# Second-layer PSUM layout: a three-deep ring for the count-building matmuls, with the windowed-sum and placement outputs moved into one bank

A Trainium2 kernel in raw Bass, reviewed for correctness before it was run.

## The reference

~~~python
import numpy as np
import jax
import jax.numpy as jnp
def _softmax(x, axis=-1):
    return jax.nn.softmax(x, axis=axis)
def _gelu(x):
    return jax.nn.gelu(x, approximate=True)
def _silu(x):
    return jax.nn.silu(x)
def _sigmoid(x):
    return jax.nn.sigmoid(x)
def _layernorm(x, axis=-1, eps=1e-05):
    m = jnp.mean(x, axis=axis, keepdims=True)
    v = jnp.var(x, axis=axis, keepdims=True)
    return (x - m) / jnp.sqrt(v + eps)
def _scatter_add(tgt, idx, src, axis=0):
    return tgt.at[idx].add(src)
def _segment_sum(src, seg, n):
    return jax.ops.segment_sum(src, seg, n)
kernel_name = 'mk_gnn_resnorm_d2_gnn_r8_ac1039'
def setup_inputs(seed: int=0):
    np.random.seed(seed)
    _w = jnp.asarray
    def _rec_inputs():
        import jax
        import jax.numpy as jnp
        _gk = jax.random.key(seed)
        x = -0.0009044 + 1 * jax.random.normal(jax.random.fold_in(_gk, 1), (12500, 32), jnp.float32)
        src = jax.random.randint(jax.random.fold_in(_gk, 2), (400000,), 0, 12500, jnp.int32)
        dst = jax.random.randint(jax.random.fold_in(_gk, 3), (400000,), 0, 12500, jnp.int32)
        _o = jnp.argsort(dst, stable=True)
        src = src[_o]
        dst = dst[_o]
        edge_attr_32 = -9.77346e-05 + 0.999888 * jax.random.normal(jax.random.fold_in(_gk, 12), (400000, 32), jnp.float32)
        return (x, src, dst, edge_attr_32)
    x, src, dst, edge_attr_32 = _rec_inputs()
    def _L0_gnn_setup():
        import jax, jax.numpy as jnp
        import numpy as np
        N_NODES = 6250
        N_EDGES = 200000
        D_FEAT = 32
        key = jax.random.key(seed)
        k1, k2, k3, k4 = jax.random.split(key, 4)
        node_feat = jax.random.normal(k1, (N_NODES, D_FEAT), dtype=jnp.float32)
        edge_feat = jax.random.normal(k2, (N_EDGES, D_FEAT), dtype=jnp.float32)
        eps = jnp.zeros((1,), dtype=jnp.float32)
        src = jax.random.randint(k3, (N_EDGES,), 0, N_NODES, dtype=jnp.int64)
        dst = jax.random.randint(k4, (N_EDGES,), 0, N_NODES, dtype=jnp.int64)
        return {'node_feat': node_feat, 'edge_feat': edge_feat, 'eps': eps, 'src': src, 'dst': dst}
    _L0_gnn_all = _L0_gnn_setup()
    _L0_gnn_in = {k: v for k, v in _L0_gnn_all.items() if k in ('eps',)}
    del _L0_gnn_all
    def _L1_gnn_setup():
        import jax, jax.numpy as jnp
        import numpy as np
        N_NODES = 12500
        key = jax.random.key(seed)
        k1, k2, k3 = jax.random.split(key, 3)
        node_f = jax.random.normal(k1, (N_NODES, 32), dtype=jnp.float32)
        src = jax.random.randint(k2, (200000,), 0, N_NODES, dtype=jnp.int64)
        dst = jax.random.randint(k3, (200000,), 0, N_NODES, dtype=jnp.int64)
        return {'node_f': node_f, 'src': src, 'dst': dst}
    _L1_gnn_all = _L1_gnn_setup()
    _L1_gnn_in = {k: v for k, v in _L1_gnn_all.items() if k in ()}
    del _L1_gnn_all
    return {'x': x, 'src': src, 'dst': dst, 'edge_attr_32': edge_attr_32, 'L0_gnn_eps': _L0_gnn_in['eps']}
def reference(x, src, dst, edge_attr_32, L0_gnn_eps):
    import jax
    import jax.numpy as jnp
    def _L0_gnn_ref(node_feat, edge_feat, eps, src, dst):
        import jax, jax.numpy as jnp
        import numpy as np
        N_NODES = 6250
        N_EDGES = 200000
        D_FEAT = 32
        m = jax.nn.relu(node_feat[src] + edge_feat)
        neigh = jax.ops.segment_sum(m, dst, num_segments=node_feat.shape[0])
        return (1.0 + eps[0]) * node_feat + neigh
    def _L1_gnn_ref(node_f, src, dst):
        import jax, jax.numpy as jnp
        import numpy as np
        N_NODES = 12500
        n = node_f.shape[0]
        ones = jnp.ones(src.shape[0], dtype=node_f.dtype)
        out_deg = jnp.clip(jax.ops.segment_sum(ones, src, num_segments=n), 1.0)
        in_deg = jnp.clip(jax.ops.segment_sum(ones, dst, num_segments=n), 1.0)
        x = node_f * jax.lax.rsqrt(out_deg)[:, None]
        agg = jax.ops.segment_sum(x[src], dst, num_segments=n)
        return agg * jax.lax.rsqrt(in_deg)[:, None]
    x = _layernorm(x + _L0_gnn_ref(x, edge_attr_32, L0_gnn_eps, src, dst), axis=-1)
    x = _layernorm(x + _L1_gnn_ref(x, src, dst), axis=-1)
    return x
_drawn_inputs = setup_inputs
def setup_inputs(seed=0):
    import zlib
    import numpy as np
    out = dict(_drawn_inputs(seed))
    spreads = {}
    factors = {}
    for name, (base, spread) in spreads.items():
        noise = np.random.default_rng([zlib.crc32(name.encode()), seed]).standard_normal(out[name].shape)
        drawn = base * np.exp(spread * noise) if base else spread * noise
        out[name] = jnp.asarray(drawn.astype(out[name].dtype))
    for name, factor in factors.items():
        out[name] = (out[name] * factor).astype(out[name].dtype)
    return out
~~~

## The kernel before

This version passed the check below.

Parts that the change does not touch are left out, as marked.

~~~python
import concourse.bass as bass
from concourse import mybir
from contextlib import ExitStack
F32, BF16, F16, I32, U32 = mybir.dt.float32, mybir.dt.bfloat16, mybir.dt.float16, mybir.dt.int32, mybir.dt.uint32
ALU = mybir.AluOpType
ACT = mybir.ActivationFunctionType
AX = mybir.AxisListType
P = 128
PARTS = 3
SPAN = 7
LN_EPS = 1e-5
ROUND = 12582912.0
def build(nc, x, src, dst, edge, eps, out, table, x1):
    N, D = x.shape
    E = src.shape[0]
    J = 25
    GE = P * J
    G = E // GE
    W = P
    C = -(-N // P)
    DE = D + 1
    D3 = PARTS * D
    TAIL = N - (P - 1) * C
    JG = 16
    NG = 3 * J
    NC = G - NG * JG // J
    CE0 = NG * JG * P
    KEYS = C * SPAN
    HK = KEYS // 2
    CH = 5
    HT = [13, J - 13]
    HS = [n * SPAN for n in HT]
    assert G * GE == E and G % 2 == 1 and NC <= P and C % 2 == 0 and CE0 + NC * GE == E and CE0 % GE == 0
    assert 0 < TAIL <= C and HK <= 512 and max(HS) <= P and J % CH == 0 and J - 1 <= C
    with ExitStack() as ctx:
        def allocators(stack):
            return (lambda name, shape, dt=F32: stack.enter_context(nc.sbuf_tensor(name, shape, dt)),
                    lambda name: stack.enter_context(nc.psum_tensor(name, [P, 512], F32)))
        sb, pb = allocators(ctx)
        def sem(name):
            return ctx.enter_context(nc.semaphore(name))
# ... lines 42 to 48 left out
        ident = sb("ident", [P, P])
        fold = sb("fold", [D3, D])
        ones = sb("ones", [P, 1])
        zero_bf = sb("zero_bf", [P, P], BF16)
        eps_t = sb("eps_t", [P, 1])
        ln_eps = sb("ln_eps", [P, 1])
        acc = sb("acc", [D3, P * C + W])
        r_out = sb("r_out", [P, C])
        r_in = sb("r_in", [P, C])
        x_parts = sb("x_parts", [P, C, D3], BF16)
        hi_all = sb("hi_all", [P, J, NC])
        key_all = sb("key_all", [P, J, NC])
# ... lines 61 to 78 left out
        class Tally:
            def __init__(self, s):
                self.s, self.n = s, 0
            def __call__(self, ins):
                ins.then_inc(self.s, 1)
                self.n += 1
                return self.n
        V, A, PE = Tally(s_v), Tally(s_a), Tally(s_pe)
        def last_dim(ap, n):
            return ap.unsqueeze(2).to_broadcast([ap.shape[0], ap.shape[1], n])
        def tiles_of(ap, n):
            return ap.unsqueeze(1).to_broadcast([P, n, P])
        def load_indices(sp, g, n, src_d, dst_d, base_d, s):
            e0, ne = g * (n * P), n * P
            sp.dma_start(src_d, src[bass.ds(e0, ne)].rearrange("(p j) -> p j", p=P)).then_inc(s, 16)
            sp.dma_start(dst_d, dst[bass.ds(e0, ne)].rearrange("(p j) -> p j", p=P)).then_inc(s, 16)
            if base_d is not None:
                sp.dma_start(base_d, dst[bass.ds(e0, 1)].unsqueeze(0).to_broadcast([P, 1])).then_inc(s, 16)
        def load_edges(sp, g, edge_d, s):
# ... lines 98 to 100 left out
        def gathers(gp, n, nodes, rows_d, src_d, s):
            for j in range(n):
# ... lines 103 to 105 left out
                ).then_inc(s, 16)
        first_layer = ctx.enter_context(ExitStack())
        x_0 = first_layer.enter_context(nc.sbuf_tensor("x_0", [P, C, D], F32))
        with nc.Block() as block:
# ... lines 110 to 114 left out
            def _(ve):
# ... lines 116 to 121 left out
                V(ve.tensor_copy(col[:, :], col_i[:, :]))
                for q, m in enumerate((D, SPAN)):
                    n = V(ve.tensor_scalar(high[:, q:q + 1], col_i[:, :], 0.5 - m / 2, 1.0 / m, ALU.add, ALU.mult))
                ve.wait_ge(s_v, n)
                n = V(ve.tensor_scalar(high[:, :], high[:, :], ROUND, ROUND, ALU.add, ALU.subtract))
                V(ve.tensor_scalar(ident[:, :], iota[:, :], col[:, 0:1], None, ALU.is_equal))
                ve.wait_ge(s_v, n)
                for q, m in enumerate((D, SPAN)):
                    n = V(ve.scalar_tensor_tensor(low[:, q:q + 1], high[:, q:q + 1], -float(m), col[:, :], ALU.mult, ALU.add))
                ve.wait_ge(s_v, n)
                V(ve.tensor_scalar(fold[:, :], iota[0:D3, 0:D], low[0:D3, 0:1], None, ALU.is_equal))
        n_const = V.n
        def layer_0():
# ... lines 135 to 140 left out
            with ExitStack() as own:
                sb, pb = allocators(own)
                src_t = sb("src_t", [P, 2, J], I32)
                dst_t = sb("dst_t", [P, 2, J], I32)
# ... lines 145 to 152 left out
                dst_hot = sb("dst_hot", [P, J, W])
                hi_hot = sb("hi_hot", [P, J, P], BF16)
                lo_hot = sb("lo_hot", [P, J, C], BF16)
                c_dst = sb("c_dst", [NC, J, P], I32)
# ... lines 157 to 165 left out
                bad = sb("bad", [NC, 1])
                agg = pb("agg")[0:DE, 0:W]
                turn = [pb(f"turn{k}") for k in range(2)]
                misc = pb("misc")
                VG = 10
                TB = 512 // NC
                ROUNDS = [(what, t, min(TB, J - t)) for what in range(2) for t in range(0, J, TB)]
                def prepare_dve(ve):
# ... lines 174 to 182 left out
                    after(ve.scalar_tensor_tensor(c_key, c_hi[:, :, :], -float(C), c_src[:, :, :], ALU.mult, ALU.add))
                    after(ve.scalar_tensor_tensor(c_key, c_key, float(SPAN), c_rel[:, :, :], ALU.mult, ALU.add))
                    n_keys = V.n
                    ve.wait_ge(s_const, 4)
# ... lines 187 to 192 left out
                    after(ve.tensor_reduce(most[:, 1:2], c_rel[:, :, :], AX.XY, ALU.min))
                    after(ve.tensor_scalar(bad[:, :], most[:, 0:1], float(SPAN - 1), None, ALU.is_gt))
                    after(ve.scalar_tensor_tensor(bad[:, :], most[:, 1:2], 0.0, bad[:, :], ALU.is_lt, ALU.add))
                    n_bad = V.n
# ... lines 197 to 199 left out
                    V(ve.tensor_scalar(lost1[:, :], misc[0:1, 2 * NC:2 * NC + 1], 0.0, None, ALU.is_gt))
                    return n_keys, n_pick, n_bad
                def prepare_pe(te):
                    te.wait_ge(s_v, n_keys)
                    for k, (what, t, m) in enumerate(ROUNDS):
                        if k >= 2:
                            te.wait_ge(s_a, k - 1)
                        for q in range(m):
                            turned = (c_hi[:, :, :], c_key)[what][:, t + q, :]
                            last = te.transpose(turn[k % 2][:, q * NC:(q + 1) * NC], turned, ident[0:NC, 0:NC])
                        PE(last)
                    te.wait_ge(s_v, n_bad)
                    for h in range(2):
                        te.matmul(misc[0:HS[h], h * NC:(h + 1) * NC], pick[:, h, 0:HS[h]], first[:, :], start=True, stop=True)
                    PE(te.matmul(misc[0:1, 2 * NC:2 * NC + 1], bad[:, :], ones[0:NC, :], start=True, stop=True))
                with nc.Block() as block:
                    @block.vector
                    def _(ve):
# ... lines 218 to 220 left out
                        def step(i, slot, g):
# ... lines 222 to 229 left out
                            ve.scalar_tensor_tensor(s_lo[:, :], s_hi[:, :], -float(C), src_t[:, slot, :], ALU.mult, ALU.add).then_inc(s_v, 1)
                            ve.tensor_tensor(hi_hot[:, :, :], tiles_of(iota[:, :], J), last_dim(s_hi[:, :], P), ALU.is_equal).then_inc(s_v, 1)
                            ve.wait_ge(s_v, v + 4)
                            ve.tensor_tensor(lo_hot[:, :, :], tiles_of(iota[:, :], J)[:, :, 0:C], last_dim(s_lo[:, :], C), ALU.is_equal).then_inc(s_v, 1)
# ... lines 234 to 237 left out
                            window = acc[0:DE, bass.ds(base, W)]
                            ve.tensor_tensor(window, window, agg[:, :], ALU.add).then_inc(s_v, 1)
                            ve.tensor_reduce(counted[D:DE, bass.ds(g, 1)], agg[D:DE, :], AX.X, ALU.add).then_inc(s_v, 1)
                        both(ve, step)
                    @block.sync
# ... lines 243 to 265 left out
                    def _(gp):
                        for h in range(2):
                            gp.iota(pick_i[:, h, :], [[1, max(HT)], [0, SPAN]], base=h * HT[0], channel_multiplier=0).then_inc(s_const, 1)
                        def step(i, slot, g):
                            gp.wait_ge(s_in[slot], (i + 1) * 64)
# ... lines 271 to 281 left out
                            sc.activation(msg[:, :, 0:D], edge_t[:, slot, :, :], ACT.Relu).then_inc(s_a, 1)
                        both(sc, step)
                    @block.tensor
                    def _(te):
                        te.wait_ge(s_v, n_const)
                        te.matmul(hist[:, :], zero_bf[:, :], zero_bf[:, 0:C], start=True, stop=False)
                        prepare_pe(te)
                        def step(i, slot, g):
                            te.wait_ge(s_v, g * VG + (v0 + 6))
                            for j in range(J):
                                te.matmul(hist[:, :], hi_hot[:, j, :], lo_hot[:, j, :], start=False, stop=False)
                            te.wait_ge(s_a, g + (len(ROUNDS) + 1))
                            for j in range(J):
                                last = te.matmul(agg[:, :], msg[:, j, :], dst_hot[:, j, :], start=(j == 0), stop=(j == J - 1))
                            last.then_inc(s_agg, 1)
                        both(te, step)
                        PE(te.matmul(hist[:, :], zero_bf[:, :], zero_bf[:, 0:C], start=False, stop=True))
                V.n += VG * G
                A.n += G
                with nc.Block() as block:
                    @block.vector
                    def _(ve):
                        ve.wait_ge(s_v, V.n)
                        n = V(ve.tensor_reduce(count[D:DE, :], counted[D:DE, :], AX.X, ALU.add))
                        ve.wait_ge(s_v, n)
                        V(ve.tensor_scalar(lost[D:DE, :], count[D:DE, :], float(E), None, ALU.not_equal))
                general_sums(0, x[:, :], J, DE, (src_t, dst_t, rows, rel, dst_hot, agg), edge_t, msg)
        n_keys = n_bad = v0 = 0
        def layer_1():
            LAST = max(NC + 1, NG)
            pairs = min(NC, NG) // 2 - 1
            def each(engine, step, last):
                step(0, 0, 0)
                step(1, 1, 0)
                with engine.Fori(0, pairs) as i:
                    for slot in range(2):
                        step(i * 2 + (2 + slot), slot, i + 1)
                for k in range(2 + 2 * pairs, last + 1):
                    step(k, k % 2, k // 2)
            def within(k, lo, hi):
                return not isinstance(k, int) or lo <= k <= hi
            with ExitStack() as own:
                sb, pb = allocators(own)
                src_t = sb("src_1", [P, 2, JG], I32)
                dst_t = sb("dst_1", [P, 2, JG], I32)
                base_t = sb("base_1", [P, 2, 1], I32)
                rows = sb("rows_1", [P, 2, JG, D3], BF16)
                rel = sb("rel_1", [P, JG])
                dst_hot = sb("dst_hot_1", [P, JG, W], BF16)
                reach = sb("reach", [P, 2, NG])
                ends = sb("ends", [P, 2])
                outside = sb("outside", [P, 1])
                hi_g = sb("hi_g", [P, 2, J])
                key_g = sb("key_g", [P, 2, J])
                hi_hot = sb("hi_hot_1", [P, 2, CH, P], BF16)
                key_hot = sb("key_hot", [P, 2, CH, KEYS], BF16)
                counts = sb("counts", [P, 2, C, J * SPAN], BF16)
                prod = sb("prod", [D3, J * SPAN])
                slots = sb("slots", [max(HS), 2, D])
                place_hot = sb("place_hot", [max(HS), 2, W])
                built = [own.enter_context(nc.psum_tensor(f"built{k}", [P, 2, 512], F32)) for k in range(2)]
                applied = pb("applied")[0:D3, 0:J * SPAN]
                agg = pb("agg_1")[0:D3, 0:W]
                small = pb("small")
                slot_ps = small[0:max(HS), 0:2 * D]
                put = small[0:D, 2 * D:2 * D + W]
                key_iota = sb("key_iota", [P, KEYS], F16)[:, :]
                l_in = [sem(f"l_in{k}") for k in range(2)]
                l_rows = [sem(f"l_rows{k}") for k in range(2)]
                l_hot = sem("l_hot")
                l_rel = sem("l_rel")
                l_keys = sem("l_keys")
                l_chunk = sem("l_chunk")
                l_place = sem("l_place")
                l_added = sem("l_added")
                l_moved = sem("l_moved")
                l_sum = sem("l_sum")
                l_built = sem("l_built")
                l_applied = sem("l_applied")
                l_slot = sem("l_slot")
                l_put = sem("l_put")
                l_counts = sem("l_counts")
                l_reach = sem("l_reach")
                l_prod = sem("l_prod")
                l_iota = sem("l_iota")
                iota_k = dst_hot[:, :, :].rearrange("p j w -> p (j w)")[:, 0:2 * KEYS].bitcast(I32)
                def counts_of(slot, t):
                    return (counts[:, slot, :, t * SPAN:(t + 1) * SPAN].rearrange("p (h c) d -> p h c d", h=2),
                            built[(slot + t) % 2][:, :, 0:HK].rearrange("p h (c d) -> p h c d", d=SPAN))
                with nc.Block() as block:
                    @block.sync
                    def _(sp):
                        def step(g, slot, use):
                            if within(g, 2, NG):
                                sp.wait_ge(l_rows[slot], use * (16 * JG))
                                sp.wait_ge(l_hot, g - 1)
                            load_indices(sp, g, JG, src_t[:, slot, :], dst_t[:, slot, :], base_t[:, slot, :], l_in[slot])
                        each(sp, step, NG - 1)
                    @block.gpsimd
                    def _(gp):
                        gp.iota(iota_k, [[1, KEYS]], base=0, channel_multiplier=0).then_inc(l_iota, 1)
                        def step(g, slot, use):
                            gp.wait_ge(l_in[slot], (use + 1) * 48)
                            gp.sem_inc(s_mark, 1)
                            if within(g, 2, NG):
                                gp.wait_ge(l_sum, g - 1)
                                gp.sem_inc(s_mark, 1)
                            gathers(gp, JG, table[:, :], rows[:, slot, :, :], src_t[:, slot, :], l_rows[slot])
                        each(gp, step, NG - 1)
                    @block.vector
                    def _(ve):
                        ve.wait_ge(l_iota, 1)
                        ve.tensor_copy(key_iota, iota_k).then_inc(l_iota, 1)
                        ve.wait_ge(l_iota, 2)
                        ve.sem_inc(l_moved, 1)
                        def step(k, slot, use):
                            hot = within(k, 0, NG - 1)
                            adding = within(k, 1, NG)
                            building = within(k, 0, NC - 1)
                            placing = within(k, 2, NC + 1)
                            HJ = JG // 2
                            def dst_hots(j0, j1):
                                return ve.tensor_tensor(dst_hot[:, j0:j1, :], tiles_of(iota_b[:, :], j1 - j0),
                                                        last_dim(rel[:, j0:j1], W), ALU.is_equal)
                            def chunk(q):
                                if not building:
                                    return
                                r = (slot + q) % 2
                                if not (isinstance(k, int) and k * J + q * CH < 2 * CH):
                                    ve.wait_ge(l_built, k * J + (q * CH - CH))
                                ve.tensor_tensor(hi_hot[:, r, :, :], tiles_of(iota_b[:, :], CH), last_dim(hi_g[:, slot, q * CH:(q + 1) * CH], P), ALU.is_equal)
                                for t in range(CH):
                                    last = ve.tensor_scalar(key_hot[:, r, t, :], key_iota, key_g[:, slot, q * CH + t:q * CH + t + 1], None, ALU.is_equal)
                                last.then_inc(l_chunk, 1)
                            if building:
                                ve.tensor_copy(hi_g[:, slot, :], hi_all[:, :, bass.ds(k, 1)].squeeze(2)).then_inc(l_keys, 1)
                                ve.tensor_copy(key_g[:, slot, :], key_all[:, :, bass.ds(k, 1)].squeeze(2)).then_inc(l_keys, 1)
                                ve.wait_ge(l_keys, k * 2 + 2)
                            chunk(0)
                            if hot:
                                if within(k, 1, NG - 1):
                                    ve.wait_ge(l_hot, k)
                                ve.wait_ge(l_in[slot], (use + 1) * 48)
                                ve.tensor_scalar(rel[:, :], dst_t[:, slot, :], base_t[:, slot, 0:1], None, ALU.subtract).then_inc(l_rel, 1)
                            if adding:
                                base = ve.value_load(first_g[0:1, bass.ds(k - 1, 1)], min_val=0, max_val=N - 1)
                                ve.wait_ge(l_sum, k)
                                if within(k, 2, NG):
                                    ve.wait_ge(l_moved, k - 1)
                                window = acc[:, bass.ds(base, W)]
                                ve.tensor_tensor(window, window, agg[:, :], ALU.add).then_inc(l_added, 1)
                            if hot:
                                ve.wait_ge(l_rel, k + 1)
                                ve.tensor_reduce(reach[:, 0:1, bass.ds(k, 1)].squeeze(2), rel[:, :], AX.X, ALU.max).then_inc(l_reach, 1)
                                ve.tensor_reduce(reach[:, 1:2, bass.ds(k, 1)].squeeze(2), rel[:, :], AX.X, ALU.min).then_inc(l_reach, 1)
                            chunk(1)
                            if hot:
                                dst_hots(0, HJ)
                            chunk(2)
                            if placing:
                                for h in range(2):
                                    ve.tensor_scalar(place_hot[0:HS[h], h, :], iota[0:HS[h], :], place[0:HS[h], h, bass.ds(k - 2, 1)], None, ALU.is_equal)
                                ve.wait_ge(l_slot, k - 1)
                                for h in range(2):
                                    last = ve.tensor_copy(slots[0:HS[h], h, :], slot_ps[0:HS[h], h * D:(h + 1) * D])
                                last.then_inc(l_place, 1)
                            chunk(3)
                            if hot:
                                dst_hots(HJ, JG).then_inc(l_hot, 1)
                            chunk(4)
                            if placing:
                                first = ve.value_load(first_i[0:1, bass.ds(k - 2, 1)], min_val=0, max_val=N - 1)
                                ve.wait_ge(l_put, k - 1)
                                ve.wait_ge(l_added, k if within(k, 2, NG) else NG)
                                window = acc[0:D, bass.ds(first, W)]
                                ve.tensor_tensor(window, window, put, ALU.add).then_inc(l_moved, 1)
                        each(ve, step, LAST)
                    @block.scalar
                    def _(sc):
                        def step(k, slot, use):
                            if within(k, 0, NC - 1):
                                for t in range(J):
                                    if t == 0 and within(k, 2, NC - 1):
                                        sc.wait_ge(l_applied, k - 1)
                                    sc.wait_ge(l_built, k * J + (t + 1))
                                    sc.activation(*counts_of(slot, t), ACT.Copy).then_inc(l_counts, 1)
                            if within(k, 1, NC):
                                sc.wait_ge(l_applied, k)
                                if within(k, 2, NC):
                                    sc.wait_ge(l_slot, k - 1)
                                sc.activation(prod[:, :], applied[:, :], ACT.Copy).then_inc(l_prod, 1)
                        each(sc, step, LAST)
                    @block.tensor
                    def _(te):
                        def step(k, slot, use):
                            other = 1 - slot
                            other_use = use + slot
                            gathered = within(k, 1, NG)
                            building = within(k, 0, NC - 1)
                            applying = within(k, 1, NC)
                            placing = within(k, 2, NC + 1)
                            for t in range(J):
                                if building:
                                    r = (slot + t // CH) % 2
                                    if t % CH == 0:
                                        te.wait_ge(l_chunk, k * (J // CH) + (t // CH + 1))
                                    if not (isinstance(k, int) and k * J + t < 2):
                                        te.wait_ge(l_counts, k * J + (t - 1))
                                    for h in range(2):
                                        last = te.matmul(built[(slot + t) % 2][:, h, 0:HK], hi_hot[:, r, t % CH, :],
                                                         key_hot[:, r, t % CH, h * HK:(h + 1) * HK], start=True, stop=True)
                                    last.then_inc(l_built, 1)
                                if gathered and t == 0:
                                    te.wait_ge(l_rows[other], other_use * (16 * JG))
                                    te.wait_ge(l_hot, k)
                                    if within(k, 2, NG):
                                        te.wait_ge(l_added, k - 1)
                                    for j in range(JG):
                                        last = te.matmul(agg[:, :], rows[:, other, j, :], dst_hot[:, j, :], start=(j == 0), stop=(j == JG - 1))
                                    last.then_inc(l_sum, 1)
                                if applying and t > 0:
                                    if t == 1:
                                        te.wait_ge(l_counts, k * J)
                                        if within(k, 2, NC):
                                            te.wait_ge(l_prod, k - 1)
                                    for c in range(C * (t - 1) // (J - 1), C * t // (J - 1)):
                                        last = te.matmul(applied[:, :], x_parts[:, c, :], counts[:, other, c, :], start=(c == 0), stop=(c == C - 1))
                                    if t == J - 1:
                                        last.then_inc(l_applied, 1)
                                if placing and t == 4:
                                    te.wait_ge(l_prod, k - 1)
                                    te.wait_ge(l_moved, k - 1)
                                    for h in range(2):
                                        last = te.matmul(slot_ps[0:HS[h], h * D:(h + 1) * D], prod[:, h * HS[0]:h * HS[0] + HS[h]],
                                                         fold[:, :], start=True, stop=True)
                                    last.then_inc(l_slot, 1)
                                if placing and t == 18:
                                    te.wait_ge(l_place, k - 1)
                                    for h in range(2):
                                        last = te.matmul(put, slots[0:HS[h], h, :], place_hot[0:HS[h], h, :], start=(h == 0), stop=(h == 1))
                                    last.then_inc(l_put, 1)
                        each(te, step, LAST)
                with nc.Block() as block:
                    @block.vector
                    def _(ve):
                        ve.wait_ge(l_reach, 2 * NG)
                        V(ve.tensor_reduce(ends[:, 0:1], reach[:, 0, :], AX.X, ALU.max))
                        ve.wait_ge(s_v, V(ve.tensor_reduce(ends[:, 1:2], reach[:, 1, :], AX.X, ALU.min)))
                        ve.wait_ge(s_v, V(ve.tensor_scalar(outside[:, :], ends[:, 0:1], float(W - 1), None, ALU.is_gt)))
                        V(ve.scalar_tensor_tensor(outside[:, :], ends[:, 1:2], 0.0, outside[:, :], ALU.is_lt, ALU.add))
                        ve.wait_ge(s_pe, PE.n + 1)
                        V(ve.scalar_tensor_tensor(lost1[:, :], small[0:1, 0:1], 0.0, lost1[:, :], ALU.is_gt, ALU.max))
                    @block.tensor
                    def _(te):
                        te.wait_ge(s_v, V.n - 1)
                        PE(te.matmul(small[0:1, 0:1], outside[:, :], ones[:, :], start=True, stop=True))
                general_sums(1, table[:, :], CH, D3, (src_t, dst_t, rows, rel, dst_hot, agg), None, None)
        def general_sums(layer, nodes, n, M, buffers, edge_t, msg):
            groups = E // (n * P)
            assert groups * n * P == E
            src_t, dst_t, rows, rel, dst_hot, agg = buffers
            v0 = V.n
            g_in, g_rows, g_v, g_a, g_pe = (sem(f"g_{what}{layer}") for what in ("in", "rows", "v", "a", "pe"))
            B = 2 if layer == 0 else 1
            IN = 48 if layer == 0 else 32
            VT = B + 3 * C
            with nc.Block() as block:
                def when_lost(engine):
                    engine.wait_ge(s_v, v0)
                    said = engine.value_load(lost[D:DE, 0:1], min_val=0, max_val=1)
                    if layer == 1:
                        said = said + engine.value_load(lost1[:, :], min_val=0, max_val=1)
                    return engine.If(said > 0)
                @block.sync
                def _(sp):
# ... lines 557 to 570 left out
                def _(ve):
                    with when_lost(ve):
                        ve.memset(acc[:, :], 0.0).then_inc(g_v, 1)
                        with ve.Fori(0, groups) as g:
# ... lines 575 to 580 left out
                            with ve.Fori(0, C) as w:
# ... lines 582 to 587 left out
                                window = acc[0:M, bass.ds(w * W, W)]
                                ve.tensor_tensor(window, window, agg[0:M, :], ALU.add).then_inc(g_v, 1)
                if layer == 0:
                    @block.scalar
# ... lines 592 to 597 left out
                def _(te):
                    with when_lost(te):
                        with te.Fori(0, groups) as g:
# ... lines 601 to 605 left out
                            with te.Fori(0, C) as w:
                                te.wait_ge(g_v, g * VT + w * 3 + (B + 2))
                                for j in range(n):
                                    lhs = msg[:, j, :] if layer == 0 else rows[:, 0, j, :]
                                    last = te.matmul(agg[0:M, :], lhs, dst_hot[:, j, :], start=(j == 0), stop=(j == n - 1))
                                last.then_inc(g_pe, 1)
        def in_steps(steps):
            tallies = {"vector": V, "scalar": A, "tensor": PE}
# ... lines 614 to 618 left out
            with nc.Block() as block:
                for engine, register in (("vector", block.vector), ("scalar", block.scalar),
                                         ("tensor", block.tensor), ("sync", block.sync)):
                    mine = [step for step in steps if step[0] == engine]
                    if not mine:
                        continue
                    @register
# ... lines 626 to 633 left out
        def finish(layer, x_n):
            K, TC = (DE, 14) if layer == 0 else (D3, 5)
            rounds = [(c, min(TC, C - c)) for c in range(0, C, TC)]
            CUT = -(-len(rounds) // 2)
            with ExitStack() as own:
                sb, pb = allocators(own)
                sums = sb(f"sums{layer}", [P, C, DE])
                y = sb(f"y{layer}", [P, C, D])
# ... lines 642 to 645 left out
                scale = sb(f"scale{layer}", [P, C])
                turn = [pb(f"turn{layer}{k}") for k in range(4)]
                steps = []
                def add(engine, name, after, issue):
                    steps.append((engine, name, after, issue))
                def turned(te, k):
                    c0, n = rounds[k]
                    for t in range(n):
                        c = c0 + t
                        last = te.transpose(turn[k % 4][:, t * K:(t + 1) * K], acc[0:K, c:c + (P - 1) * C + 1:C], ident[0:K, 0:K])
                    return last
                for k, (c0, n) in enumerate(rounds):
                    add("tensor", f"turned {k}", [f"sums {k - 4}"] if k >= 4 else [], lambda te, k=k: turned(te, k))
# ... lines 659 to 667 left out
                for h, (c0, c1, last_round) in enumerate(parts):
                    def wide(ap, c0=c0, c1=c1):
                        return ap[:, c0:c1].unsqueeze(2).to_broadcast([P, c1 - c0, D])
                    def of(t, c0=c0, c1=c1):
                        return t[:, c0:c1, 0:D]
                    def cols(t, c0=c0, c1=c1):
                        return t[:, c0:c1]
                    q = []
                    def step(engine, name, after, issue, h=h, q=q):
                        q.append((engine, f"{name} {'ab'[h]}", [f"{a} {'ab'[h]}" if isinstance(a, str) else f"{a[0]}" for a in after], issue))
                    last_sums = (f"sums {last_round}",)
                    if layer == 0:
# ... lines 680 to 697 left out
                    if layer == 0:
# ... lines 699 to 702 left out
                        for n in range(PARTS):
                            def cut(c0=c0, c1=c1, n=n):
                                return x_parts[:, c0:c1, n * D:(n + 1) * D]
                            step("scalar", f"part {n}", [f"left {n}"], lambda sc, of=of, cut=cut: sc.activation(cut(), of(sq), ACT.Copy))
                            if n < PARTS - 1:
# ... lines 708 to 714 left out
                    else:
                        step("sync", "stored", ["output"], lambda sp, c0=c0, c1=c1: sp.dma_start(
                            out[0:(P - 1) * C, :].rearrange("(p c) d -> p c d", c=C)[:, c0:c1, :], x_n[0:P - 1, c0:c1, :]).then_inc(s_out, 16))
                        if c0 < TAIL:
                            step("sync", "last stored", [], lambda sp, c0=c0, c1=min(c1, TAIL): sp.dma_start(
                                out[(P - 1) * C + c0:(P - 1) * C + c1, :].unsqueeze(0), x_n[P - 1:P, c0:c1, :]).then_inc(s_out, 16))
                    queues.append(q)
                if layer == 0:
                    def ready(ve):
                        ve.wait_ge(s_x, 48)
                        return ve.tensor_scalar(eps_t[:, :], eps_t[:, :], 2.0, None, ALU.add)
                    add("vector", "eps", [], ready)
                    cleared = ("vector", "cleared", [f"turned {len(rounds) - 1}"], lambda ve: ve.memset(acc[:, :], 0.0))
                else:
                    add("sync", "x_n", [], lambda sp: sp.dma_start(x_n[:, :, :], x1.rearrange("(p c) d -> p c d", c=C)).then_inc(s_x, 16))
                    def ready(ve):
                        ve.wait_ge(s_x, 64)
                        return ve.memset(scale[:, :], 1.0)
                    add("vector", "ready", [], ready)
                first, second = queues
                while first or second:
                    if first:
                        steps.append(first.pop(0))
                    if second and len(first) < len(second):
                        steps.append(second.pop(0))
                if layer == 0:
                    steps.append(cleared)
                stores = sum(engine == "sync" and name != "x_n" for engine, name, _, _ in steps)
                stored[0] += 16 * stores
                def all_stored(sp, n=stored[0]):
# ... lines 745 to 748 left out
        hist = first_layer.enter_context(nc.psum_tensor("hist", [P, 512], F32))[:, 0:C]
# ... lines 750 to 753 left out
        with nc.sbuf_tensor("x_1", [P, C, D], F32) as x_1:
            finish(1, x_1)
_INS = ['x', 'src', 'dst', 'edge_attr_32', 'L0_gnn_eps']
def kernel(**inputs):
# ... lines 758 to 763 left out
    for name in _INS:
        a = _np.ascontiguousarray(inputs[name])
        arrays[f"in_{name}"] = a
        args.append(nc.dram_tensor(f"in_{name}", a.shape, _mybir.dt.from_np(a.dtype), kind="ExternalInput").ap())
    n, d = inputs['x'].shape
    out = nc.dram_tensor("out", (n, d), _mybir.dt.float32, kind="ExternalOutput").ap()
    padded = -(-n // P) * P
    table = nc.dram_tensor("table", (padded, PARTS * d), _mybir.dt.bfloat16, kind="Internal").ap()
    x1 = nc.dram_tensor("x1", (padded, d), _mybir.dt.float32, kind="Internal").ap()
    build(nc, *args, out, table, x1)
    r = _run(nc, [arrays], core_ids=[0])
    return r.results[0]["out"]
~~~

## The change

The change gives the tensor engine more room ahead of the scalar engine while the per-chunk count tables are built, by rotating three two-bank `built` buffers instead of two. A static table `RING` maps each of the 25 turns to a buffer, and `since(t)` gives the distance back to the previous user of that buffer, so the wait on `l_counts` is exact for every turn. To stay within eight PSUM banks, the windowed sum `agg` and the small placement outputs `slot_ps` and `put` now sit in disjoint columns of one bank, `shared`.

~~~diff
--- before.py
+++ after.py
@@ -338,12 +338,13 @@
                 counts = sb("counts", [P, 2, C, J * SPAN], BF16)
                 prod = sb("prod", [D3, J * SPAN])
                 slots = sb("slots", [max(HS), 2, D])
                 place_hot = sb("place_hot", [max(HS), 2, W])
-                built = [own.enter_context(nc.psum_tensor(f"built{k}", [P, 2, 512], F32)) for k in range(2)]
+                built = [own.enter_context(nc.psum_tensor(f"built{k}", [P, 2, 512], F32)) for k in range(3)]
                 applied = pb("applied")[0:D3, 0:J * SPAN]
-                agg = pb("agg_1")[0:D3, 0:W]
-                small = pb("small")
+                shared = pb("shared")
+                agg = shared[0:D3, 0:W]
+                small = shared[:, W:512]
                 slot_ps = small[0:max(HS), 0:2 * D]
                 put = small[0:D, 2 * D:2 * D + W]
                 key_iota = sb("key_iota", [P, KEYS], F16)[:, :]
                 l_in = [sem(f"l_in{k}") for k in range(2)]
@@ -364,11 +365,14 @@
                 l_reach = sem("l_reach")
                 l_prod = sem("l_prod")
                 l_iota = sem("l_iota")
                 iota_k = dst_hot[:, :, :].rearrange("p j w -> p (j w)")[:, 0:2 * KEYS].bitcast(I32)
+                RING = [t % 3 for t in range(J - 1)] + [1]
+                def since(t):
+                    return next(d for d in range(1, J) if RING[(t - d) % J] == RING[t])
                 def counts_of(slot, t):
                     return (counts[:, slot, :, t * SPAN:(t + 1) * SPAN].rearrange("p (h c) d -> p h c d", h=2),
-                            built[(slot + t) % 2][:, :, 0:HK].rearrange("p h (c d) -> p h c d", d=SPAN))
+                            built[RING[t]][:, :, 0:HK].rearrange("p h (c d) -> p h c d", d=SPAN))
                 with nc.Block() as block:
                     @block.sync
                     def _(sp):
                         def step(g, slot, use):
@@ -484,12 +488,12 @@
                                 if building:
                                     r = (slot + t // CH) % 2
                                     if t % CH == 0:
                                         te.wait_ge(l_chunk, k * (J // CH) + (t // CH + 1))
-                                    if not (isinstance(k, int) and k * J + t < 2):
-                                        te.wait_ge(l_counts, k * J + (t - 1))
+                                    if not (isinstance(k, int) and k * J + t < since(t)):
+                                        te.wait_ge(l_counts, k * J + (t + 1 - since(t)))
                                     for h in range(2):
-                                        last = te.matmul(built[(slot + t) % 2][:, h, 0:HK], hi_hot[:, r, t % CH, :],
+                                        last = te.matmul(built[RING[t]][:, h, 0:HK], hi_hot[:, r, t % CH, :],
                                                          key_hot[:, r, t % CH, h * HK:(h + 1) * HK], start=True, stop=True)
                                     last.then_inc(l_built, 1)
                                 if gathered and t == 0:
                                     te.wait_ge(l_rows[other], other_use * (16 * JG))
~~~

## The check

The check is the build for the chip, then a run in the instruction-level simulator with its race detector on. The run must end, and the outputs must be finite and agree with the reference within bounds. The ways it can end:

A. it passes
B. a data race: two accesses to the same memory (SBUF, PSUM or DRAM) that nothing orders, a PSUM bank conflict among them
C. a semaphore race: a wait that different increments can meet, or an increment or clear that is not ordered with a wait and can change what the wait sees
D. deadlock or hang: instructions wait on each other for ever, whether the build finds the cycle, the simulator stops, or the run times out
E. NaN or inf turns up in an output or on the way
F. wrong values: finite, but they differ from the reference by more than the check allows
G. a read of memory that was never written or still holds another tile's data, or an access out of bounds
H. the build refuses the kernel: no space, an operand or instruction that the hardware rules do not allow, or a check of the builder such as low-precision accumulation
I. the chip stops the program with an error

## The review, before the run

**Sizes.** C = 98, J = 25, KEYS = 686, HK = 343, G = 125, NG = 75, NC = 77, LAST = 78.

**PSUM space.** Three `built` tensors take 6 banks, and `applied` and `shared` take one each, which is exactly 8. This needs `hist` released first. It lives in `first_layer` with `x_0`, and `finish(1, …)` reloads from `x1`, so that stack is presumably closed before `layer_1`. The closing line is not shown, so some risk remains.

**Columns.** `agg` is 0..127, `slot_ps` 128..191 and `put` 192..319. They are disjoint and inside 512.

**Ring.** `RING` is 0,1,2,… up to t = 23 → 2, then t = 24 → 1.
- `since` is 4 for t = 0, 2 for t = 1, 4 for t = 2, 3 for t = 3..23 and 2 for t = 24.
- The last user has index kJ + t − since, so the wait `k * J + (t + 1 - since(t))` is exact.
- At k = 0 turns 0, 1 and 2 skip the wait, and t = 3 waits for 1.
- Scalar reads `built[RING[t]]` after `l_built >= k*J + (t + 1)`. Safe, with no cycle: the wait always names an earlier turn.

**Accumulation groups in `shared`.** The 16 `agg` matmuls, the two `slot_ps` matmuls and the two `put` matmuls are each issued contiguously on one engine. No open group loses its bits to another's `start=True`, and cleared bits leave the data in place.

**Bank sharing between engines.** The Trainium skill's PSUM page says TensorE and VectorE may not touch one bank and 32-partition quadrant together, even at disjoint columns. `agg` covers partitions 0..95, `slot_ps` 0..90 and `put` 0..31, so every pair overlaps in quadrants. Each pair now needs an order:
- PE `agg` write at k against the DVE `slot_ps` read at k−1: PE already waited `l_place` at t = 18 of step k−1. Safe.
- PE `agg` write at k against the DVE `put` read at k−1: `l_hot` and `l_added` come too early. But t = 0 first waits `l_chunk >= 5k + 1`, and chunk(0) of step k follows that read in DVE order. Every gathered k (at most 75) also builds (at most 76). Safe.
- PE `slot_ps` write at k against the DVE `put` read at k−1: `te.wait_ge(l_moved, k - 1)`. Safe.
- PE `put` write at t = 18 against the DVE reads of `agg` and `slot_ps` at k: `l_place >= k - 1` follows both. Safe.
- PE `slot_ps` write at t = 4 of step k against the DVE `agg` read of step k: no order found.

**The last pair with numbers, k = 2.** PE finishes `agg` at t = 0 and raises `l_sum` to 2. DVE passes `ve.wait_ge(l_sum, k)`, runs `ve.tensor_tensor(window, window, agg[:, :], ALU.add)` and raises `l_added` to 2.

PE meanwhile goes through t = 1..3 to `placing and t == 4`, which waits only `l_prod >= 1` and `l_moved >= 1`. The initial `ve.sem_inc(l_moved, 1)` already meets the second. The `l_counts` and `l_prod` waits come from the scalar engine, which waits only on PE. The next `l_chunk` wait, for chunk(1) after the add, comes at t = 5, one turn too late. `l_added >= 2` is first required by PE at t = 0 of step 3.

So nothing orders the DVE read of `shared` with the PE write of `shared`, for k = 2..75. Before the change these were separate banks. The existing `l_moved` wait at t = 4 looks like this same guard, for `put` against `slot_ps` in `small`; `agg` joined the bank without one.

By time the add probably ends well before t = 4, since three turns of matmuls and evacuations intervene. A checker that judges only by overlap in time could miss it; one that follows semaphores should report it.

**Least trusted place:** the `slot_ps` matmul at `t == 4`, which lacks a wait on `l_added >= k` (capped at NG).

**Rest.** The final `small[0:1, 0:1]` matmul and `general_sums` use `shared` in later blocks, with `s_v`/`s_pe` waits on the former. Numerics and SBUF are unchanged.

A 16%, B 75%, C 1%, D 2%, E 0.5%, F 2%, G 0.5%, H 2.5%, I 0.5%.

Forecast: B

## The result

The version failed with a data race.

~~~text
PsumBankConflict: PSUM bank conflict (core 0): PE WRITE(shared) and the earlier DVE READ(shared) both use PSUM bank 7, partitions 0-31, and nothing orders them: the earlier instruction is DVE instruction #1402 and engine PE is only synchronized with DVE instructions through #1400. Two engines may not access one 2048-byte PSUM bank within the same 32-partition quadrant at the same time, reads included and whether or not their bytes overlap (here partitions 0-95 on DVE and 0-90 on PE): the bank is one single-ported RAM per partition and the hardware does not arbitrate. On trn2 the NEFF runs to completion and NRT reports TRAINIUM_NC_ERROR_TYPE_PSUM_COLLISION (NRT_EXEC_COMPLETED_WITH_ERR, code 1004), a colliding read can return corrupted data and a colliding Activation or DVE write is mostly dropped; measured for every pairing of a PE write, an Activation read or write and a DVE read or write in one block, clean across quadrants and across banks. Order the two with a semaphore wait, or put them on different banks. (neuron-cc's scheduler fences such pairs, in a pass concourse does not run; Tile serializes the accesses to each PSUM bank.)
Prior Instruction I-1957 : DVE TensorTensor out=[dt.float32@acc_set:R[DVE_tmp_1960][[12672, 96], [1, 128]]] in=[dt.float32@acc_set:R[DVE_tmp_1960][[12672, 96], [1, 128]], dt.float32@shared_set:[[512, 96], [1, 128]]] op=AluOpType.add  update:S[l_added]++1
Current Instruction I-3278 :  PE Matmult wait:S[l_moved]>=R[PE_tmp_3221] out=[dt.float32@shared_set+128:[[512, 91], [1, 32]]] in=[dt.float32@fold_set:[[32, 96], [1, 32]], dt.float32@prod_set:[[175, 96], [1, 91]]] start_tensor_calc=True stop_tensor_calc=True tile_size=(128, 128) tile_position=(0, 0) 
~~~

## The repair

A later version passed the same check. Against the failing version:

~~~diff
--- before.py
+++ after.py
@@ -494,32 +494,34 @@
                                     for h in range(2):
                                         last = te.matmul(built[RING[t]][:, h, 0:HK], hi_hot[:, r, t % CH, :],
                                                          key_hot[:, r, t % CH, h * HK:(h + 1) * HK], start=True, stop=True)
                                     last.then_inc(l_built, 1)
                                 if gathered and t == 0:
                                     te.wait_ge(l_rows[other], other_use * (16 * JG))
                                     te.wait_ge(l_hot, k)
                                     if within(k, 2, NG):
                                         te.wait_ge(l_added, k - 1)
+                                        te.wait_ge(l_moved, k - 1)
                                     for j in range(JG):
                                         last = te.matmul(agg[:, :], rows[:, other, j, :], dst_hot[:, j, :], start=(j == 0), stop=(j == JG - 1))
                                     last.then_inc(l_sum, 1)
                                 if applying and t > 0:
                                     if t == 1:
                                         te.wait_ge(l_counts, k * J)
                                         if within(k, 2, NC):
                                             te.wait_ge(l_prod, k - 1)
                                     for c in range(C * (t - 1) // (J - 1), C * t // (J - 1)):
                                         last = te.matmul(applied[:, :], x_parts[:, c, :], counts[:, other, c, :], start=(c == 0), stop=(c == C - 1))
                                     if t == J - 1:
                                         last.then_inc(l_applied, 1)
                                 if placing and t == 4:
                                     te.wait_ge(l_prod, k - 1)
+                                    te.wait_ge(l_added, k if gathered else NG)
                                     te.wait_ge(l_moved, k - 1)
                                     for h in range(2):
                                         last = te.matmul(slot_ps[0:HS[h], h * D:(h + 1) * D], prod[:, h * HS[0]:h * HS[0] + HS[h]],
                                                          fold[:, :], start=True, stop=True)
                                     last.then_inc(l_slot, 1)
                                 if placing and t == 18:
                                     te.wait_ge(l_place, k - 1)
                                     for h in range(2):
                                         last = te.matmul(put, slots[0:HS[h], h, :], place_hot[0:HS[h], h, :], start=(h == 0), stop=(h == 1))
~~~

## Which parts matter

Each of these was run through the same check:

- only the part of the repair at lines 503 to 503 (from `for j in range(JG):`) of the failing version: failed with a data race, as before
- only the part of the repair at lines 517 to 517 (from `te.wait_ge(l_moved, k - 1)`) of the failing version: passed the check

## Why

**What shared a bank.** The change replaced `agg = pb("agg_1")[0:D3, 0:W]` and `small = pb("small")` with two slices of one tensor, `shared = pb("shared")`. The columns are disjoint: `agg` takes 0 to 127 and `slot_ps` takes 128 to 191. The bank and the partitions are not disjoint. `agg` spans partitions 0 to 95, and the first half of `slot_ps` spans 0 to 90, since `HS[0]` is 13 * 7 = 91. Any TensorE write of one and VectorE access of the other now need an order that separate banks did not require.

**The two instructions.** The earlier one is `ve.tensor_tensor(window, window, agg[:, :], ALU.add).then_inc(l_added, 1)`. The tool shows it reading 96 partitions by 128 columns of `shared_set` and updating `S[l_added]++1`. The later one is the `slot_ps` matmul at `if placing and t == 4:`. The tool shows it writing `shared_set+128`, 91 partitions by 32 columns, from `fold` and `prod`, with a wait on `l_moved`.

**Why nothing orders them.** Within step k:
1. PE runs the `agg` matmuls at t = 0 and raises `l_sum`.
2. DVE passes `ve.wait_ge(l_sum, k)` and starts the add.
3. PE continues through t = 1 to 4. Its `l_counts` and `l_prod` waits name ScalarE, which in this layer waits only on PE.
4. At t = 4 PE waits on `l_prod` and on `te.wait_ge(l_moved, k - 1)`. That `l_moved` value belongs to the `put` add of the previous step, or to the initial `sem_inc` when k is 2.

Of all PE's waits before that write, the one that reaches furthest into DVE's program order is the `l_chunk` wait at t = 0, for chunk(0). In DVE order chunk(0) is followed by the `rel` subtraction and then the add. If waits and register loads are not numbered, that gives #1400, #1401 and #1402, which agrees with "only synchronized with DVE instructions through #1400". That numbering is an inference. The wait value is a register, so the report comes from the `Fori` body, which covers k = 2 to 73. The trip is not shown.

**The repair.** The run with only the line-517 part passed. It adds `te.wait_ge(l_added, k if gathered else NG)` before the `slot_ps` matmuls. This is a cure: PE cannot write `slot_ps` until the add of the same step has completed. For k = 76 to 78 there is no add, so the wait asks for the final count, NG = 75. It creates no cycle. The add needs `l_sum` at k, which PE raised at t = 0, and DVE's own earlier work.

The other added line, `te.wait_ge(l_moved, k - 1)` before the `agg` matmuls, failed as before when run alone. It guards the DVE read of `put` in step k-1 against the next `agg` write. That pair is already ordered: t = 0 waits on `l_chunk` for chunk(0) of step k, and DVE issues chunk(0) after that read. Every gathering step (k up to 75) is also a building step (k up to 76). The passing run without this line agrees.

**Not part of the fault.** `RING`, `since` and the third `built` buffer were left alone by the repair and passed. They matter only because six banks for `built` and one for `applied` leave a single bank for the rest.

**Not settled.** No run shows whether the two accesses overlapped in time in the simulator, or what the outputs of the failing version would have been.

## On a chip

It could do harm: the Trainium skill's PSUM page states that a TensorE write and a VectorE read in the same bank and quadrant at the same time raise a collision error even at disjoint columns, and that the colliding read mostly gets wrong data. Whether the two would meet in time is not shown; PE's matmuls of turns 1 to 4 stand between the `agg` and `slot_ps` writes, but DVE waits such as the one on `l_in[slot]` precede the add and can delay it.

## The review in hindsight

The review was right, and its mechanism is the one in the tool message. The deciding step was to list every PE write in `shared` against the DVE reads of the other regions there, by quadrant, and to name a semaphore for each. Only one pair came up empty: "PE `slot_ps` write at t = 4 of step k against the DVE `agg` read of step k: no order found."

It then showed that later waits come too late: the next `l_chunk` wait, for chunk(1) after the add, is at t = 5, and PE first requires `l_added` for this add at t = 0 of the next step. It also proposed a wait on `l_added >= k` capped at NG, which is the line that passes alone.

Its other close call held too. It judged the `agg` write against the earlier `put` read safe through chunk(0), and the run without the extra `l_moved` line passed.

Its reservation about whether `hist` was released in time did not materialise: the program was built and ran to the conflict. No real flaw is seen.

## What to carry to other kernels

When two PSUM tensors are merged into one bank, disjoint columns are not enough: list every pair of accesses by different engines that share a 32-partition quadrant, reads included, and every such pair of TensorE writes from different row tiles, and name the wait, drain or barrier that orders each pair. For each wait, check which instruction in the other engine's program order raises it, because a wait on the previous step's work says nothing about this step's. Work that probably finishes in time is not ordered; the checker here follows synchronization, and one wait on the right counter cleared it.
